# Second-layer Strassen pipeline: schedule of the residual loads, slot order of the right operand, and the hand-over from layer one

A Trainium2 kernel in raw Bass, reviewed for correctness before it was run.

## The reference

~~~python
import numpy as np
import jax
import jax.numpy as jnp
def _softmax(x, axis=-1):
    return jax.nn.softmax(x, axis=axis)
def _gelu(x):
    return jax.nn.gelu(x, approximate=True)
def _silu(x):
    return jax.nn.silu(x)
def _sigmoid(x):
    return jax.nn.sigmoid(x)
def _layernorm(x, axis=-1, eps=1e-05):
    m = jnp.mean(x, axis=axis, keepdims=True)
    v = jnp.var(x, axis=axis, keepdims=True)
    return (x - m) / jnp.sqrt(v + eps)
def _scatter_add(tgt, idx, src, axis=0):
    return tgt.at[idx].add(src)
def _segment_sum(src, seg, n):
    return jax.ops.segment_sum(src, seg, n)
kernel_name = 'mk_gnn_preln_d1_gnn_r8_fece94'
def setup_inputs(seed: int=0):
    np.random.seed(seed)
    _w = jnp.asarray
    def _rec_inputs():
        import jax
        import jax.numpy as jnp
        _gk = jax.random.key(seed)
        x = -6.415e-05 + 1 * jax.random.normal(jax.random.fold_in(_gk, 1), (1250, 1024), jnp.float32)
        _s = jax.random.randint(jax.random.fold_in(_gk, 2), (20000,), 0, 1250, jnp.int32)
        _d = jax.random.randint(jax.random.fold_in(_gk, 3), (20000,), 0, 1250, jnp.int32)
        _loop = jnp.arange(1250, dtype=jnp.int32)
        src = jnp.concatenate([_s, _d, _loop])
        dst = jnp.concatenate([_d, _s, _loop])
        _o = jnp.argsort(dst, stable=True)
        src = src[_o]
        dst = dst[_o]
        return (x, src, dst)
    x, src, dst = _rec_inputs()
    def _L0_gnn_setup():
        import jax, jax.numpy as jnp
        import numpy as np
        N_NODES = 1250
        N_EDGES = 10000
        D = 1024
        def _sage_sum(h, src, dst, Ws, Wn, b):
            h_neigh = jax.ops.segment_sum(h[src], dst, num_segments=N_NODES)
            return h @ Ws + h_neigh @ Wn + b
        key = jax.random.key(seed)
        ks = jax.random.split(key, 8)
        s = 1.0 / np.sqrt(D)
        x = jax.random.normal(ks[0], (N_NODES, D), dtype=jnp.float32)
        edge_index = jax.random.randint(ks[1], (2, N_EDGES), 0, N_NODES, dtype=jnp.int32)
        Ws1 = jax.random.normal(ks[2], (D, D), dtype=jnp.float32) * s
        Wn1 = jax.random.normal(ks[3], (D, D), dtype=jnp.float32) * s
        b1 = jnp.zeros((D,), dtype=jnp.float32)
        Ws2 = jax.random.normal(ks[4], (D, D), dtype=jnp.float32) * s
        Wn2 = jax.random.normal(ks[5], (D, D), dtype=jnp.float32) * s
        b2 = jnp.zeros((D,), dtype=jnp.float32)
        return {'x': x, 'edge_index': edge_index, 'Ws1': Ws1, 'Wn1': Wn1, 'b1': b1, 'Ws2': Ws2, 'Wn2': Wn2, 'b2': b2}
    _L0_gnn_all = _L0_gnn_setup()
    _L0_gnn_in = {k: v for k, v in _L0_gnn_all.items() if k in ('Ws1', 'Wn1', 'b1', 'Ws2', 'Wn2', 'b2')}
    del _L0_gnn_all
    return {'x': x, 'src': src, 'dst': dst, 'L0_gnn_Ws1': _L0_gnn_in['Ws1'], 'L0_gnn_Wn1': _L0_gnn_in['Wn1'], 'L0_gnn_b1': _L0_gnn_in['b1'], 'L0_gnn_Ws2': _L0_gnn_in['Ws2'], 'L0_gnn_Wn2': _L0_gnn_in['Wn2'], 'L0_gnn_b2': _L0_gnn_in['b2']}
def reference(x, src, dst, L0_gnn_Ws1, L0_gnn_Wn1, L0_gnn_b1, L0_gnn_Ws2, L0_gnn_Wn2, L0_gnn_b2):
    import jax
    import jax.numpy as jnp
    def _L0_gnn_ref(x, edge_index, Ws1, Wn1, b1, Ws2, Wn2, b2):
        import jax, jax.numpy as jnp
        import numpy as np
        N_NODES = 1250
        N_EDGES = 10000
        D = 1024
        def _sage_sum(h, src, dst, Ws, Wn, b):
            h_neigh = jax.ops.segment_sum(h[src], dst, num_segments=N_NODES)
            return h @ Ws + h_neigh @ Wn + b
        src, dst = (edge_index[0], edge_index[1])
        h = _sage_sum(x, src, dst, Ws1, Wn1, b1)
        h = _sage_sum(h, src, dst, Ws2, Wn2, b2)
        return h
    edge_index = jnp.stack([src, dst])
    h = jnp.maximum(_layernorm(x, axis=-1), 0.0)
    x = x + _L0_gnn_ref(h, edge_index, L0_gnn_Ws1, L0_gnn_Wn1, L0_gnn_b1, L0_gnn_Ws2, L0_gnn_Wn2, L0_gnn_b2)
    return x
_drawn_inputs = setup_inputs
def setup_inputs(seed=0):
    import zlib
    import numpy as np
    out = dict(_drawn_inputs(seed))
    spreads = {'L0_gnn_b1': (0.0, 0.8), 'L0_gnn_b2': (0.0, 0.8)}
    factors = {}
    for name, (base, spread) in spreads.items():
        noise = np.random.default_rng([zlib.crc32(name.encode()), seed]).standard_normal(out[name].shape)
        drawn = base * np.exp(spread * noise) if base else spread * noise
        out[name] = jnp.asarray(drawn.astype(out[name].dtype))
    for name, factor in factors.items():
        out[name] = (out[name] * factor).astype(out[name].dtype)
    return out
~~~

## The kernel before

This version deadlocked:

~~~text
DeadlockException: Deadlock detected!
simulate(): machine quiescent with 23 timeline(s) still parked — deadlock:
  core 0 I-1274: parked on SemWait { wait: SyncWait { sync_type: semaphore, id: 203, ant_name: Some("x2_in_0"), wait_mode: sem_ge_imm, wait_value: Some(160), wait_reg: None }, receive_overhead_ns: 35 }
  core 0 I-1276: parked on DeviceAcquire { device: Engine { engine: Pool, component: WAIT_STAGE }, role: OTHER, parts: DeviceParts { mask: 65535, mode: 0 } }
  core 0 I-1824: parked on SemWait { wait: SyncWait { sync_type: semaphore, id: 196, ant_name: Some("right_summed"), wait_mode: sem_ge_imm, wait_value: Some(14), wait_reg: None }, receive_overhead_ns: 8 }
  core 0 I-1826: parked on DeviceAcquire { device: Engine { engine: Activation, component: WAIT_STAGE }, role: OTHER, parts: DeviceParts { mask: 65535, mode: 0 } }
  core 0 I-1828: parked on DeviceAcquire { device: Engine { engine: Activation, component: WAIT_STAGE }, role: OTHER, parts: DeviceParts { mask: 65535, mode: 0 } }
  core 0 I-1830: parked on DeviceAcquire { device: Engine { engine: Activation, component: WAIT_STAGE }, role: OTHER, parts: DeviceParts { mask: 65535, mode: 0 } }
  core 0 I-1832: parked on DeviceAcquire { device: Engine { engine: Activation, component: WAIT_STAGE }, role: OTHER, parts: DeviceParts { mask: 65535, mode: 0 } }
  core 0 I-1834: parked on DeviceAcquire { device: Engine { engine: Activation, component: WAIT_STAGE }, role: OTHER, parts: DeviceParts { mask: 65535, mode: 0 } }
[cut]
~~~

Parts that the change does not touch are left out, as marked.

~~~python
import concourse.bass as bass
from concourse import mybir
from contextlib import ExitStack
F32 = mybir.dt.float32
F32R = mybir.dt.float32r
F16 = mybir.dt.float16
I32 = mybir.dt.int32
ALU = mybir.AluOpType
ACT = mybir.ActivationFunctionType
P = 128
N = 1250
D = 1024
E = 41250
KF = D // P
NT = -(-N // P)
LAST = N - (NT - 1) * P
NPAD = NT * P
HALF = D // 2
HI, LO = 0, 1
PRODUCTS = ((HI, HI), (HI, LO), (LO, HI))
CH = ((0, 416), (416, 416), (832, 418))
WIN = 16
NW = NPAD // WIN
WPT = P // WIN
ROW = 5
ROWX = 16
EROWS = E // ROW
SAMPLE = 3
EP = 125
EPP = E // EP
RPP = EPP // ROW
NSAMP = RPP // SAMPLE
KEY = WIN + 2
ANY = 8
NCOL = NT * WIN
GROUP = 3
NG = -(-NW // GROUP)
HOT = 4
NS = NW // 2
SPW = WPT // 2
SLAB_LAG = 6
EPS = 1e-5
EARLY = 8
LEAD, SPAN = 0, 80
LO_LAG = 8
HOT_AHEAD = 3
KB = KF // 2
MB = NT // 2
ROWS2 = MB * P
LEFT = {1: ((0, 0), (1, 1), ALU.add), 2: ((1, 0), (1, 1), ALU.add), 3: ((0, 0),), 4: ((1, 1),),
        5: ((0, 0), (0, 1), ALU.add), 6: ((1, 0), (0, 0), ALU.subtract), 7: ((0, 1), (1, 1), ALU.subtract)}
RIGHT = {1: ((0, 0), (1, 1), ALU.add), 2: ((0, 0),), 3: ((0, 1), (1, 1), ALU.subtract), 4: ((1, 0), (0, 0), ALU.subtract),
         5: ((1, 1),), 6: ((0, 0), (0, 1), ALU.add), 7: ((1, 0), (1, 1), ALU.add)}
TARGETS = {1: ((0, 0, ALU.add), (1, 1, ALU.add)), 2: ((1, 0, ALU.add), (1, 1, ALU.subtract)),
           3: ((0, 1, ALU.add), (1, 1, ALU.add)), 4: ((0, 0, ALU.add), (1, 0, ALU.add)),
           5: ((0, 0, ALU.subtract), (0, 1, ALU.add)), 6: ((1, 1, ALU.add),), 7: ((0, 0, ALU.add),)}
SEQUENCE = (("s", 3), ("s", 6), ("y", 7), ("s", 7), ("y", 4), ("s", 4), ("y", 1), ("s", 1), ("y", 5), ("s", 5),
            ("y", 2), ("s", 2), ("y", 3), ("y", 6))
STEPS = len(SEQUENCE) * KB
PARTIALS = len(SEQUENCE) * MB
BANKS2 = (6, 7, 0, 1, 2, 3, 4, 5)
RAW_SLOTS = 3
EARLY_RAW = KB
# ... lines 64 to 156 left out
def gnn_kernel(nc, x, src, dst, ws1, wn1, b1, ws2, wn2, b2, out):
    edge_rows = nc.dram_tensor("edge_rows", (EROWS + P + 3, ROWX), F16, kind="Internal").ap()
    y1_dram = nc.dram_tensor("y1_dram", (N, D), F32, kind="Internal").ap()
    ctx = ExitStack()
    with ctx:
# ... lines 162 to 164 left out
        def sem(name):
            return ctx.enter_context(nc.semaphore(name))
# ... lines 167 to 169 left out
        HT = at("HT", [P, 2, KF, NPAD], F32R, 0)
        AT = at("AT", [P, NT, NPAD], F32R, AT0)
        xin = at("xin", [P, NT, D], F32, AT0)
        hbuf = at("hbuf", [P, 2, D], F32, AT0 + NT * D * 4)
        W = at("W", [P, KF, 2, HALF], F32R, W0)
# ... lines 175 to 178 left out
        HOT_END = o
# ... lines 180 to 240 left out
        PS = ctx.enter_context(nc.psum_tensor("PS", [P, 8, 512], F32))
        PSF = PS[:, :, :].rearrange("p b n -> p (b n)")
# ... lines 243 to 262 left out
        left_summed = sem("left_summed"); left_hi = sem("left_hi"); left_lo = sem("left_lo")
        right_summed = sem("right_summed"); right_hi = sem("right_hi"); right_lo = sem("right_lo")
        step_done = sem("step_done"); tile_done = sem("tile_done")
        act_evicted = sem("act_evicted"); dve_evicted = sem("dve_evicted")
# ... lines 267 to 269 left out
        COUNT_BANKS = (4, 5)
        ACH = ((0, 4), (4, 4), (8, 2))
        CHBANK = ((0, 1, 2), (3, 4, 5))
# ... lines 273 to 284 left out
        def _(sp):
# ... lines 286 to 290 left out
            def load_w(m, half, k):
                sp.dma_start(W_raw[:, k, LO, :],
                             m[k * P:(k + 1) * P, half * HALF:(half + 1) * HALF]).then_inc(w_raw[k], 16)
            def load_x_tile(t):
# ... lines 295 to 332 left out
            def load_w_st(j):
                sp.dma_start(W_st_raw[:, LO, :, :],
                             ws1[:, j * P:(j + 1) * P].rearrange("(k p) c -> p k c", p=P)).then_inc(wst_in, 16)
            for what, n in sync_order():
# ... lines 337 to 353 left out
            for j in range(KF):
# ... lines 355 to 359 left out
                if j:
                    sp.wait_ge(h1_done, j)
                sp.dma_start(y_st_raw[:, LO, 0:NT - 1, :],
                             y1_dram[0:(NT - 1) * P, j * P:(j + 1) * P].rearrange("(s p) c -> p s c", p=P)).then_inc(yst_in, 16)
                sp.dma_start(y_st_raw[:LAST, LO, NT - 1, :],
                             y1_dram[(NT - 1) * P:N, j * P:(j + 1) * P]).then_inc(yst_in, 16)
            def quarter(n, which, to):
                what, m = SEQUENCE[n // KB]
                row, col = RIGHT[m][which]
                return sp.dma_start(to, (ws2 if what == "s" else wn2)[row * HALF + n % KB * P:row * HALF + (n % KB + 1) * P,
                                                                      col * HALF:(col + 1) * HALF])
            def load_right(n):
                if right_is_sum(n // KB):
                    r = right_sums(n)
                    if r < EARLY_RAW:
                        for which in range(2):
                            quarter(n, which, raw_early[:, r, which, :]).then_inc(raw_early_in[r], 16)
                    else:
                        if r >= EARLY_RAW + RAW_SLOTS:
                            sp.wait_ge(right_summed, r - RAW_SLOTS + 1)
                        elif r == EARLY_RAW + RAW_SLOTS - 1:
                            sp.wait_ge(h1_done, KF)
                        for which in range(2):
                            quarter(n, which, raw[:, (r - EARLY_RAW) % RAW_SLOTS, which, :]).then_inc(
                                raw_in[(r - EARLY_RAW) % RAW_SLOTS], 16)
                else:
                    wait_step(sp, n - KB)
                    quarter(n, 0, right_sum[:, n % KB, LO, :]).then_inc(right_in[n % KB], 16)
            def load_x(half, t):
                r = rows_of(t)
                sp.dma_start(s2[:r, t, half * HALF:(half + 1) * HALF],
                             x[t * P:t * P + r, half * HALF:(half + 1) * HALF]).then_inc(x2_in[half], 16)
            sp.wait_ge(wst_used, KF)
            for n in range(EARLY_RAW):
                load_right(n)
            for half in (1, 0):
                sp.dma_start(b2_sb[:, half, 1, :], b2[half * HALF:(half + 1) * HALF].partition_broadcast(P)).then_inc(b2_in, 16)
            for n in range(EARLY_RAW, EARLY_RAW + RAW_SLOTS - 1):
                load_right(n)
            for t in range(NT):
                load_x(1, t)
            for n in range(EARLY_RAW + RAW_SLOTS - 1, STEPS):
                load_right(n)
                if 2 * KB <= n < 2 * KB + NT:
                    load_x(0, n - 2 * KB)
            for half in range(2):
                for t in range(NT):
                    r = rows_of(t)
                    sp.wait_ge(out_ready, half * NT + t + 1)
                    sp.dma_start(out[t * P:t * P + r, half * HALF:(half + 1) * HALF],
                                 s2[:r, t, half * HALF:(half + 1) * HALF]).then_inc(out_saved, 16)
            sp.wait_ge(out_saved, 2 * NT * 16)
        @block.gpsimd
        def _(pool):
            nc.gpsimd.memset(unused[:, 5:6], 0.0).then_inc(warm, 1)
            nc.gpsimd.memset(minus_half[:, :], -0.5).then_inc(pool_self, 1)
            nc.gpsimd.memset(pad_row[:, :], -1.0).then_inc(setup, 1)
            nc.gpsimd.memset(edge_f16[:, :, 3 * ROW:ROWX], 0.0).then_inc(setup, 1)
            nc.gpsimd.iota(win_start[:, :], pattern=[[WIN, NW]], base=0, channel_multiplier=0,
                           allow_small_or_imprecise_dtypes=True).then_inc(setup, 1)
            nc.gpsimd.memset(unused[:, 0:1], 0.0).then_inc(hot_free, 2 * HOT)
            nc.gpsimd.memset(unused[:, 2:3], 0.0).then_inc(y1_freed, Y1_BANKS)
            nc.gpsimd.memset(unused[:, 3:4], 0.0).then_inc(h1_freed, 3 + 1)
            nc.gpsimd.memset(ident[:, :], 0.0).then_inc(pool_self, 1)
            pool.wait_ge(pool_self, 2)
            nc.gpsimd.affine_select(out=ident[:, :], in_=ident[:, :], compare_op=ALU.not_equal, fill=1.0,
                                    base=0, pattern=[[-1, P]], channel_multiplier=1).then_inc(setup, 1)
            nc.gpsimd.memset(ones_f16[:, :], 1.0).then_inc(setup, 1)
            nc.gpsimd.memset(ones[:, :], 1.0).then_inc(setup, 1)
            def w_low(n, k):
                pool.wait_ge(w_hi, n + 1)
                nc.gpsimd.tensor_tensor(W[:, k, LO, :], W_raw[:, k, LO, :], W[:, k, HI, :].bitcast(F32),
                                        ALU.subtract).then_inc(w_lo, 1)
            def scale_and_bias(t):
                r, m = rows_of(t), mv[:rows_of(t), t % 2, :]
                pool.wait_ge(var_ready, t + 1)
                if t >= 2:
                    pool.wait_ge(h_ready, t - 1)
                nc.gpsimd.tensor_tensor(norm[:r, t % 2, 1:2], m[:, 1:2], minus_half[:r, :], ALU.pow).then_inc(norm_self, 1)
                pool.wait_ge(norm_self, t + 1)
                nc.gpsimd.tensor_tensor(norm[:r, t % 2, 0:1], m[:, 0:1], norm[:r, t % 2, 1:2], ALU.mult).then_inc(norm_ready, 1)
            scale_and_bias(0)
            w_low(0, 0)
# ... lines 443 to 449 left out
            for t in range(3, NT):
                scale_and_bias(t)
                if t == 4:
                    nc.gpsimd.iota(iota_m[:, :, :], pattern=[[1, P], [0, 2]], base=0, channel_multiplier=0,
                                   allow_small_or_imprecise_dtypes=True).then_inc(iotas, 1)
                if t == 5:
                    nc.gpsimd.iota(iota_n[:, :, :], pattern=[[KEY, NT], [1, WIN], [0, 2]], base=0, channel_multiplier=0,
                                   allow_small_or_imprecise_dtypes=True).then_inc(iotas, 1)
            for a in range(NT):
# ... lines 459 to 463 left out
                def pairs(tile):
                    return tile[:, a * SPW:(a + 1) * SPW, :, :].rearrange("p u i e -> p u e i")
                nc.gpsimd.tensor_copy(pairs(pair_m), in_pairs(0))
                nc.gpsimd.tensor_tensor(place, place, win_start[:, a * WPT:(a + 1) * WPT].unsqueeze(2).to_broadcast([P, WPT, ROW]),
                                        ALU.subtract).then_inc(clipped, 1)
                pool.wait_ge(clipped, 2 * a + 1)
                nc.gpsimd.tensor_scalar(place, place, -1.0, float(WIN), ALU.max, ALU.min).then_inc(clipped, 1)
                pool.wait_ge(clipped, 2 * a + 2)
                nc.gpsimd.tensor_tensor(pairs(pair_key), in_pairs(1), in_pairs(2), ALU.add).then_inc(rebased, 1)
            pool.wait_ge(h1_done, 1)
            nc.gpsimd.memset(h1T[:, :, N:NPAD], 0.0).then_inc(h1_padded, 1)
            def add_bias(t):
                r = rows_of(t)
                pool.wait_ge(b2_in, 32)
                pool.wait_ge(x2_in[0], 16 * NT)
                nc.gpsimd.tensor_tensor(s2[:r, t, 0:HALF], s2[:r, t, 0:HALF], b2_sb[:r, 0, 1, :],
                                        ALU.add).then_inc(x2_biased[0], 1)
            pool.wait_ge(h1_padded, 1)
            for n in range(STEPS):
                (p, k), m = divmod(n, KB), SEQUENCE[n // KB][1]
                if n >= KB and (right_is_sum(p) or new_left(p) and left_is_sum(p)):
                    wait_step(pool, n - KB)
                if new_left(p) and left_is_sum(p):
                    a, b, op = LEFT[m]
                    pool.wait_ge(h1_freed, 1 + 3 + 3 * (KB if a[1] == b[1] == 0 else KF))
                    nc.gpsimd.tensor_tensor(left_sum[:, k, LO, :], h1_block(*a, k), h1_block(*b, k), op).then_inc(left_summed, 1)
                if right_is_sum(p):
                    r = right_sums(n)
                    if r < EARLY_RAW:
                        pool.wait_ge(raw_early_in[r], 32)
                        if r == 0:
                            pool.wait_ge(h1_done, KF)
                        pair = raw_early[:, r, :, :]
                    else:
                        pool.wait_ge(raw_in[(r - EARLY_RAW) % RAW_SLOTS], 32 * ((r - EARLY_RAW) // RAW_SLOTS + 1))
                        pair = raw[:, (r - EARLY_RAW) % RAW_SLOTS, :, :]
                    nc.gpsimd.tensor_tensor(right_sum[:, k, LO, :], pair[:, 0, :], pair[:, 1, :],
                                            RIGHT[m][2]).then_inc(right_summed, 1)
                if 3 * KB <= n < 3 * KB + NT:
                    add_bias(n - 3 * KB)
        @block.scalar
        def _(act):
            def w_high(n, k):
                act.wait_ge(w_raw[k], 16 * (n // KF + 1))
                nc.scalar.activation(W[:, k, HI, :], W_raw[:, k, LO, :], ACT.Copy).then_inc(w_hi, 1)
            def save_y1(i):
                r = rows_of(i % NT)
                act.wait_ge(y1_done, i + 1)
                if i >= 2:
                    act.wait_ge(y1_saved[i % 2], 16 * (i // 2))
                nc.scalar.activation(y1_out[:r, i % 2, :], PS[:r, BR1 + i % Y1_BANKS, :], ACT.Copy).then_inc(y1_freed, 1)
            def transposed_high(t):
                r, b = rows_of(t), 2 * (t % 2)
                act.wait_ge(h_turned, t + 1)
                nc.scalar.activation(HT[:, HI, :, t * P:t * P + r],
                                     PSF[:, b * 512:b * 512 + D].rearrange("p (k c) -> p k c", k=KF)[:, :, 0:r],
                                     ACT.Copy).then_inc(ht_hi, 1)
            def normalize(t):
                r = rows_of(t)
                act.wait_ge(norm_ready, t + 1)
                if t >= 2:
# ... lines 525 to 547 left out
            def w_st_high(j):
                act.wait_ge(wst_in, 16 * j + 16)
                nc.scalar.activation(W_st[:, HI, :, :], W_st_raw[:, LO, :, :], ACT.Copy).then_inc(wst_hi, 1)
            def save_counts(g):
                n = min(GROUP, NW - g * GROUP)
                act.wait_ge(hot_free, 2 * HOT + g * GROUP + n)
                nc.scalar.activation(
                    AT[:, :, g * GROUP * WIN:(g * GROUP + n) * WIN].rearrange("p c (w d) -> p c w d", w=n),
                    PS[:, COUNT_BANKS[g % 2], 0:n * NCOL].rearrange("p (w c d) -> p c w d", w=n, c=NT),
                    ACT.Copy, accum_out=degree[:, g:g + 1]).then_inc(counts_saved, 1)
            for what, n in scalar_order():
                if what == "slab":
# ... lines 560 to 568 left out
            with act.If(redo != 0):
                for t in range(NT):
# ... lines 571 to 573 left out
                    nc.scalar.activation(any_cols[:, :, :], PSF[:, 0:NT * P].rearrange("p (c d) -> p c d", c=NT),
                                         ACT.Copy).then_inc(g_saved, 1)
            def stationary_high(j):
                w_st_high(j)
                y_st_high(j)
            def y_st_high(j):
                act.wait_ge(yst_in, 32 * j + 32)
                nc.scalar.activation(y_st[:, HI, 0:NT - 1, :], y_st_raw[:, LO, 0:NT - 1, :], ACT.Copy).then_inc(yst_hi, 1)
                nc.scalar.activation(y_st[:LAST, HI, NT - 1, :], y_st_raw[:LAST, LO, NT - 1, :], ACT.Copy).then_inc(yst_hi, 1)
            def h1_save(j, parity):
                act.wait_ge(h1_done, j + 1)
                for c, (o_, w_) in enumerate(CH):
                    nc.scalar.activation(h1T[:, bass.ds(j, 1), o_:o_ + w_], PS[:, CHBANK[parity][c], 0:w_].unsqueeze(1),
                                         ACT.Identity, bias=b1_sb[:, bass.ds(j, 1)]).then_inc(h1_freed, 1)
            act.wait_ge(consts_in, 16)
# ... lines 589 to 595 left out
            def evict(p):
                for q, i, row, col, _, engine in evictions():
                    if q == p and engine == "ACT":
                        g = p * MB + i
                        act.wait_ge(tile_done, g + 1)
                        if (row, col) == (1, 1):
                            act.wait_ge(x2_biased[0], NT)
                        nc.scalar.activation(result("y", row, col, i), PS[:, BANKS2[g % 8], :], ACT.Copy).then_inc(act_evicted, 1)
            def y2_split_high(half, t):
                r = rows_of(t)
                act.wait_ge(left_summed, left_sums(10 if half == 0 else len(SEQUENCE) - 1))
                act.wait_ge(dve_evicted, writes_of("y", t // MB, half, t % MB)[-1][2])
                nc.scalar.activation(y2_high[:r, 1 - half, t, :], y2[:r, t, half * HALF:(half + 1) * HALF],
                                     ACT.Copy).then_inc(y2_hi, 1)
            act.wait_ge(h1_padded, 1)
            for n in range(STEPS):
                (p, k), m = divmod(n, KB), SEQUENCE[n // KB][1]
                if n == KB:
                    h1_save(KF - 1, 1)
                if new_left(p):
                    if left_is_sum(p):
                        act.wait_ge(left_summed, left_sums(p) - KB + k + 1)
                        whole = left_sum[:, k, LO, :]
                    else:
                        if n >= KB:
                            wait_step(act, n - KB)
                        act.wait_ge(h1_freed, 1 + 3 + 3 * (KF if n >= KB else KB))
                        whole = h1_block(*LEFT[m][0], k)
                    nc.scalar.activation(left[:, k, HI, :], whole, ACT.Copy).then_inc(left_hi, 1)
                if right_is_sum(p):
                    act.wait_ge(right_summed, right_sums(n) + 1)
                else:
                    act.wait_ge(right_in[k], 16 * right_copies(n))
                nc.scalar.activation(right[:, k, HI, :], right_sum[:, k, LO, :], ACT.Copy).then_inc(right_hi, 1)
                if k == 2 and n >= KB:
                    evict(p - 1)
                if 11 * KB <= n < 11 * KB + NT:
                    y2_split_high(0, n - 11 * KB)
            evict(len(SEQUENCE) - 1)
            for t in range(NT):
                y2_split_high(1, t)
        @block.vector
        def _(dve):
            count = [0]
            def chain(ins):
                ins.then_inc(dve_self, 1)
                count[0] += 1
                dve.wait_ge(dve_self, count[0])
            def statistics(t):
                r = rows_of(t)
                if t == 0:
                    dve.wait_ge(x_in_first, 16)
                    nc.vector.bn_stats(stats[:r, t % 2, 0, :], xin[:r, t, 0:HALF])
                dve.wait_ge(x_in_t[t], 16)
                if t >= 2:
                    dve.wait_ge(norm_ready, t - 1)
                if t:
                    nc.vector.bn_stats(stats[:r, t % 2, 0, :], xin[:r, t, 0:HALF])
# ... lines 654 to 657 left out
            def low_of_h(t):
                r, b = rows_of(t), 2 * (t % 2)
                dve.wait_ge(ht_hi, t + 1)
                nc.vector.tensor_tensor(
                    HT[:, LO, :, t * P:t * P + r],
                    PSF[:, b * 512:b * 512 + D].rearrange("p (k c) -> p k c", k=KF)[:, :, 0:r],
                    HT[:, HI, :, t * P:t * P + r].bitcast(F32), ALU.subtract).then_inc(ht_lo, 1)
            def cast_edges():
                dve.wait_ge(edges_in, 32)
# ... lines 667 to 683 left out
            def find_rows():
                dve.wait_ge(counted, 1)
                chain(nc.vector.tensor_scalar(row_f[:, :], PS[0:1, 5, 0:NW], float(SAMPLE), float(-SAMPLE), ALU.mult, ALU.add))
                chain(nc.vector.tensor_scalar(row_f[:, :], row_f[:, :], 0.0, None, ALU.max))
                nc.vector.tensor_copy(row_i[:, :], row_f[:, :]).then_inc(row_found, 1)
# ... lines 689 to 710 left out
            def w_low(n, k):
                dve.wait_ge(w_hi, n + 1)
                nc.vector.tensor_tensor(W[:, k, LO, :], W_raw[:, k, LO, :], W[:, k, HI, :].bitcast(F32),
                                        ALU.subtract).then_inc(w_lo, 1)
            for what, n in vector_order():
# ... lines 716 to 723 left out
            dve.wait_ge(check_summed, 1)
            chain(nc.vector.tensor_scalar(flag_f[0:1, 0:1], PS[0:1, 0, 0:1], float(E), None, ALU.not_equal))
            nc.vector.tensor_copy(flag[0:1, 0:1], flag_f[0:1, 0:1]).then_inc(flag_ready, 1)
            dve.wait_ge(flag_ready, 1)
            redo = dve.value_load(flag[0:1, 0:1], min_val=0, max_val=1)
            with dve.If(redo != 0):
# ... lines 730 to 734 left out
                for t in range(NT):
# ... lines 736 to 743 left out
                    dve.wait_ge(g_self, NT + 3 * t + 3)
                    with dve.Fori(0, RPP // 2) as pair:
                        for q in range(2 * ROW):
                            odd, i = divmod(q, ROW)
                            dve.wait_ge(g_free, pair * (2 * ROW) + (t * EPP + q + 1))
                            nc.vector.tensor_scalar(any_m[:EP, q % 2, :], iota_m[:EP, :, 0],
                                                    edges[:, bass.ds(pair * 2 + odd, 1), 0, i], None, ALU.is_equal)
                            nc.vector.tensor_scalar(any_n[:EP, q % 2, :], any_iota[:EP, :, :].rearrange("p c d -> p (c d)"),
                                                    any_key[:, bass.ds(pair * 2 + odd, 1), i], None, ALU.is_equal).then_inc(g_ready, 1)
            with dve.Fori(0, KF) as j:
                dve.wait_ge(wst_hi, j + 1)
                nc.vector.tensor_tensor(W_st[:, LO, :, :], W_st_raw[:, LO, :, :], W_st[:, HI, :, :].bitcast(F32),
                                        ALU.subtract).then_inc(wst_lo, 1)
                dve.wait_ge(yst_hi, 2 * j + 2)
                nc.vector.tensor_tensor(y_st[:, LO, 0:NT - 1, :], y_st_raw[:, LO, 0:NT - 1, :],
                                        y_st[:, HI, 0:NT - 1, :].bitcast(F32), ALU.subtract).then_inc(yst_lo, 1)
                nc.vector.tensor_tensor(y_st[:LAST, LO, NT - 1, :], y_st_raw[:LAST, LO, NT - 1, :],
                                        y_st[:LAST, HI, NT - 1, :].bitcast(F32), ALU.subtract).then_inc(yst_lo, 1)
            def add_bias(t):
                r = rows_of(t)
# ... lines 764 to 767 left out
            def evict(p):
                what = SEQUENCE[p][0]
                for q, i, row, col, op, engine in evictions():
                    if q == p and engine == "DVE":
# ... lines 772 to 774 left out
                        if earlier:
                            dve.wait_ge(dve_evicted if earlier[-1][1] == "DVE" else act_evicted, earlier[-1][2])
                        else:
                            dve.wait_ge(x2_biased[col], t + 1)
                        dve.wait_ge(tile_done, g + 1)
                        c = result(what, row, col, i)[:r, :]
                        nc.vector.tensor_tensor(c, c, PS[:r, BANKS2[g % 8], :], op).then_inc(dve_evicted, 1)
                        done[0] += 1
            def y2_split_low(half, t):
                r, c = rows_of(t), slice(half * HALF, (half + 1) * HALF)
                dve.wait_ge(y2_hi, half * NT + t + 1)
                nc.vector.tensor_tensor(y2_low[:r, t, c], y2[:r, t, c], y2_high[:r, 1 - half, t, :].bitcast(F32),
                                        ALU.subtract).then_inc(y2_lo, 1)
            for n in range(STEPS):
                (p, k), m = divmod(n, KB), SEQUENCE[n // KB][1]
                if n == KB - 1:
                    for t in range(NT):
                        add_bias(t)
                if new_left(p):
                    dve.wait_ge(left_hi, left_number(p, k) + 1)
                    whole = left_sum[:, k, LO, :] if left_is_sum(p) else h1_block(*LEFT[m][0], k)
                    nc.vector.tensor_tensor(left[:, k, LO, :], whole, left[:, k, HI, :].bitcast(F32),
                                            ALU.subtract).then_inc(left_lo, 1)
                dve.wait_ge(right_hi, n + 1)
                nc.vector.tensor_tensor(right[:, k, LO, :], right_sum[:, k, LO, :], right[:, k, HI, :].bitcast(F32),
                                        ALU.subtract).then_inc(right_lo, 1)
                if k == 2 and n >= KB:
                    evict(p - 1)
                if 11 * KB <= n < 11 * KB + NT:
                    y2_split_low(0, n - 11 * KB)
            evict(len(SEQUENCE) - 1)
            for t in range(NT):
                y2_split_low(1, t)
            for half in range(2):
                for t in range(NT):
                    g, r = PARTIALS + half * NT + t, rows_of(t)
                    c = s2[:r, t, half * HALF:(half + 1) * HALF]
                    dve.wait_ge(dve_evicted, done[0])
                    dve.wait_ge(tile_done, g + 1)
                    nc.vector.tensor_tensor(c, c, PS[:r, BANKS2[g % 8], :], ALU.add).then_inc(out_ready, 1)
        @block.tensor
        def _(pe):
            def count_window(w):
                g, col, (u, e) = group_of(w), w % GROUP * NCOL, divmod(w, 2)
                pe.wait_ge(hot_ready, u + 1)
                if w % GROUP == 0 and g >= 2:
                    pe.wait_ge(counts_saved, g - 1)
                for i in range(ROW):
                    ins = nc.tensor.matmul(PS[:, COUNT_BANKS[g % 2], col:col + NCOL], hot_m[:, u % HOT, i, :, e],
                                           hot_n[:, u % HOT, i, :, e], start=i == 0, stop=i == ROW - 1)
                ins.then_inc(hot_free, 1)
            def slab_products(bank, t, k, first, last):
                r = rows_of(t)
                for m, (a, b) in enumerate(PRODUCTS):
                    ins = nc.tensor.matmul(PS[:r, bank, :], HT[:, a, k, t * P:t * P + r], W[:, k, b, :],
                                           start=first and m == 0, stop=last and m == 2)
                return ins
            def y1_products(i, k, first, last):
                (half, t), bank = divmod(i, NT), BR1 + i % Y1_BANKS
# ... lines 834 to 836 left out
                if t == 0:
                    pe.wait_ge(w_lo, half * KF + k + 1)
                ins = slab_products(bank, t, k, first, last)
                if last:
                    ins.then_inc(y1_done, 1)
                elif t == NT - 1:
                    ins.then_inc(w_used, 1)
            pe.wait_ge(setup, 6)
            def transposes(t):
# ... lines 846 to 849 left out
                for k in range(KF):
                    c = 2 * (t % 2) * 512 + k * P
                    last = nc.tensor.transpose(PSF[:, c:c + r], hbuf[:r, t % 2, k * P:(k + 1) * P], ident[:r, :r])
                last.then_inc(h_turned, 1)
            transposes(0)
            for i in range(EARLY):
                for k in range(KF):
# ... lines 857 to 861 left out
                    if i == 1 and k == 1:
                        pe.wait_ge(sampled, 1)
                        for q in range(NSAMP):
                            ins = nc.tensor.matmul(PS[0:1, 5, 0:NW], ones_f16[:EP, :], samples[:, q, :],
                                                   start=q == 0, stop=q == NSAMP - 1)
                        ins.then_inc(counted, 1)
            pe.wait_ge(ht_lo, NT)
            for what, *rest in stage1_order():
# ... lines 870 to 875 left out
                else:
                    pe.wait_ge(check_ready, 1)
                    nc.tensor.matmul(PS[0:1, 0, 0:1], ones[:, :], check[:, :], start=True, stop=True).then_inc(check_summed, 1)
            pe.wait_ge(flag_ready, 1)
            redo = pe.value_load(flag[0:1, 0:1], min_val=0, max_val=1)
            with pe.If(redo != 0):
                for t in range(NT):
# ... lines 883 to 885 left out
                    for bank, (c, n) in enumerate(ACH):
                        nc.tensor.matmul(PS[:, bank, 0:n * P], zeros[:EP, :], any_n[:EP, 0, c * P:(c + n) * P], start=True, stop=False)
                    with pe.Fori(0, RPP // 2) as pair:
                        for q in range(2 * ROW):
                            pe.wait_ge(g_ready, pair * (2 * ROW) + (t * EPP + q + 1))
                            for bank, (c, n) in enumerate(ACH):
                                ins = nc.tensor.matmul(PS[:, bank, 0:n * P], any_m[:EP, q % 2, :],
                                                       any_n[:EP, q % 2, c * P:(c + n) * P], start=False, stop=False)
                            ins.then_inc(g_free, 1)
                    for bank, (c, n) in enumerate(ACH):
                        ins = nc.tensor.matmul(PS[:, bank, 0:n * P], zeros[:EP, :], any_iota[:EP, c:c + n, :],
                                               start=False, stop=True)
                    ins.then_inc(g_counts, 1)
                pe.wait_ge(g_written, 16 * NT)
            def feature_tile(j, parity, dt):
# ... lines 901 to 903 left out
                for k in range(KF):
                    for m, (a, b) in enumerate(PRODUCTS):
                        for c, (o_, w_) in enumerate(CH):
                            ins = nc.tensor.matmul(PS[:, banks[c], 0:w_], W_st[:, a, k, :], HT[:, b, k, o_:o_ + w_],
                                                   start=k == 0 and m == 0, stop=False)
                ins.then_inc(wst_used, 1)
                pe.wait_ge(yst_lo, j * 2 + 2)
                for s in range(NT):
                    r = rows_of(s)
                    for part in (HI, LO):
                        for c, (o_, w_) in enumerate(CH):
                            ins = nc.tensor.matmul(PS[:, banks[c], 0:w_], y_st[:r, part, s, :].bitcast(dt),
                                                   AT[:r, s, o_:o_ + w_].bitcast(dt),
                                                   start=False, stop=s == NT - 1 and part == LO)
                ins.then_inc(h1_done, 1)
            def bank_free(g):
                if g < 8:
                    if g >= 2:
                        pe.wait_ge(h1_freed, 1 + 3 + 3 * (KF if BANKS2[g] > 2 else KF - 1))
                elif g - 8 < PARTIALS:
                    pe.wait_ge(act_evicted, evicted("ACT", g - 8))
                    pe.wait_ge(dve_evicted, evicted("DVE", g - 8))
                else:
                    pe.wait_ge(out_ready, g - 8 - PARTIALS + 1)
            def partial_products(p):
                for k in range(KB):
                    pe.wait_ge(left_lo, left_number(p, k) + 1)
                    pe.wait_ge(right_lo, p * KB + k + 1)
                    for i in range(MB):
                        g = p * MB + i
                        if k == 0:
                            bank_free(g)
                        for j, (a, b) in enumerate(PRODUCTS):
                            ins = nc.tensor.matmul(PS[:, BANKS2[g % 8], :], left[:, k, a, i * P:(i + 1) * P], right[:, k, b, :],
                                                   start=k == 0 and j == 0, stop=k == KB - 1 and j == 2)
                        if k == KB - 1:
                            ins.then_inc(tile_done, 1)
                    if k < KB - 1:
                        ins.then_inc(step_done, 1)
            def neighbours(half, t, dt):
                g = PARTIALS + half * NT + t
                bank_free(g)
                for s in range(NT):
                    r = rows_of(s)
                    if t == 0:
                        pe.wait_ge(y2_lo, half * NT + s + 1)
                    for part in (HI, LO):
                        y = y2_high[:r, 1 - half, s, :] if part == HI else y2_low[:r, s, half * HALF:(half + 1) * HALF]
                        ins = nc.tensor.matmul(PS[:rows_of(t), BANKS2[g % 8], :],
                                               AT[:r, s, t * P:t * P + rows_of(t)].bitcast(dt), y.bitcast(dt),
                                               start=s == 0 and part == HI, stop=s == NT - 1 and part == LO)
                ins.then_inc(tile_done, 1)
            for want, dt in ((0, F32R), (1, F32)):
                with pe.If(redo == want):
                    with pe.Fori(0, KF // 2) as q:
                        for parity in range(2):
                            feature_tile(q * 2 + parity, parity, dt)
                    for p in range(len(SEQUENCE)):
# ... lines 962 to 965 left out
def kernel(x, src, dst, L0_gnn_Ws1, L0_gnn_Wn1, L0_gnn_b1, L0_gnn_Ws2, L0_gnn_Wn2, L0_gnn_b2):
# ... lines 967 to 971 left out
    for name, a in (("x", x), ("src", src), ("dst", dst), ("ws1", L0_gnn_Ws1), ("wn1", L0_gnn_Wn1), ("b1", L0_gnn_b1),
# ... lines 973 to 975 left out
        args.append(nc.dram_tensor(name + "_in", a.shape, mybir.dt.from_np(a.dtype), kind="ExternalInput").ap())
    args.append(nc.dram_tensor("out_0", (N, D), F32, kind="ExternalOutput").ap())
# ... lines 978 to 981 left out
~~~

## The change

The residual's first column half is now loaded in one burst, right after `load_right(7)` and before the later right-operand loads that depend on the Pool engine's progress, so the Pool bias additions find all ten tiles. The four slots of `right` and `right_sum` are filled and consumed in descending order on every engine. Slot 0, which shares bytes with a layer-one buffer, is then written last. The Pool engine can therefore form the first three right sums while the last feature tile is still running, and waits for `h1_done` only before the fourth.

~~~diff
--- before.py
+++ after.py
@@ -383,9 +383,9 @@
                             quarter(n, which, raw[:, (r - EARLY_RAW) % RAW_SLOTS, which, :]).then_inc(
                                 raw_in[(r - EARLY_RAW) % RAW_SLOTS], 16)
                 else:
                     wait_step(sp, n - KB)
-                    quarter(n, 0, right_sum[:, n % KB, LO, :]).then_inc(right_in[n % KB], 16)
+                    quarter(n, 0, right_sum[:, KB - 1 - n % KB, LO, :]).then_inc(right_in[n % KB], 16)
             def load_x(half, t):
                 r = rows_of(t)
                 sp.dma_start(s2[:r, t, half * HALF:(half + 1) * HALF],
                              x[t * P:t * P + r, half * HALF:(half + 1) * HALF]).then_inc(x2_in[half], 16)
@@ -399,10 +399,11 @@
             for t in range(NT):
                 load_x(1, t)
             for n in range(EARLY_RAW + RAW_SLOTS - 1, STEPS):
                 load_right(n)
-                if 2 * KB <= n < 2 * KB + NT:
-                    load_x(0, n - 2 * KB)
+                if n == 2 * KB - 1:
+                    for t in range(NT):
+                        load_x(0, t)
             for half in range(2):
                 for t in range(NT):
                     r = rows_of(t)
                     sp.wait_ge(out_ready, half * NT + t + 1)
@@ -490,15 +491,15 @@
                 if right_is_sum(p):
                     r = right_sums(n)
                     if r < EARLY_RAW:
                         pool.wait_ge(raw_early_in[r], 32)
-                        if r == 0:
+                        if r == KB - 1:
                             pool.wait_ge(h1_done, KF)
                         pair = raw_early[:, r, :, :]
                     else:
                         pool.wait_ge(raw_in[(r - EARLY_RAW) % RAW_SLOTS], 32 * ((r - EARLY_RAW) // RAW_SLOTS + 1))
                         pair = raw[:, (r - EARLY_RAW) % RAW_SLOTS, :, :]
-                    nc.gpsimd.tensor_tensor(right_sum[:, k, LO, :], pair[:, 0, :], pair[:, 1, :],
+                    nc.gpsimd.tensor_tensor(right_sum[:, KB - 1 - k, LO, :], pair[:, 0, :], pair[:, 1, :],
                                             RIGHT[m][2]).then_inc(right_summed, 1)
                 if 3 * KB <= n < 3 * KB + NT:
                     add_bias(n - 3 * KB)
         @block.scalar
@@ -625,9 +626,9 @@
                 if right_is_sum(p):
                     act.wait_ge(right_summed, right_sums(n) + 1)
                 else:
                     act.wait_ge(right_in[k], 16 * right_copies(n))
-                nc.scalar.activation(right[:, k, HI, :], right_sum[:, k, LO, :], ACT.Copy).then_inc(right_hi, 1)
+                nc.scalar.activation(right[:, KB - 1 - k, HI, :], right_sum[:, KB - 1 - k, LO, :], ACT.Copy).then_inc(right_hi, 1)
                 if k == 2 and n >= KB:
                     evict(p - 1)
                 if 11 * KB <= n < 11 * KB + NT:
                     y2_split_high(0, n - 11 * KB)
@@ -795,9 +796,9 @@
                     whole = left_sum[:, k, LO, :] if left_is_sum(p) else h1_block(*LEFT[m][0], k)
                     nc.vector.tensor_tensor(left[:, k, LO, :], whole, left[:, k, HI, :].bitcast(F32),
                                             ALU.subtract).then_inc(left_lo, 1)
                 dve.wait_ge(right_hi, n + 1)
-                nc.vector.tensor_tensor(right[:, k, LO, :], right_sum[:, k, LO, :], right[:, k, HI, :].bitcast(F32),
+                nc.vector.tensor_tensor(right[:, KB - 1 - k, LO, :], right_sum[:, KB - 1 - k, LO, :], right[:, KB - 1 - k, HI, :].bitcast(F32),
                                         ALU.subtract).then_inc(right_lo, 1)
                 if k == 2 and n >= KB:
                     evict(p - 1)
                 if 11 * KB <= n < 11 * KB + NT:
@@ -933,9 +934,9 @@
                         g = p * MB + i
                         if k == 0:
                             bank_free(g)
                         for j, (a, b) in enumerate(PRODUCTS):
-                            ins = nc.tensor.matmul(PS[:, BANKS2[g % 8], :], left[:, k, a, i * P:(i + 1) * P], right[:, k, b, :],
+                            ins = nc.tensor.matmul(PS[:, BANKS2[g % 8], :], left[:, k, a, i * P:(i + 1) * P], right[:, KB - 1 - k, b, :],
                                                    start=k == 0 and j == 0, stop=k == KB - 1 and j == 2)
                         if k == KB - 1:
                             ins.then_inc(tile_done, 1)
                     if k < KB - 1:
~~~

## The check

The check is the build for the chip, then a run in the instruction-level simulator with its race detector on. The run must end, and the outputs must be finite and agree with the reference within bounds. The ways it can end:

A. it passes
B. a data race: two accesses to the same memory (SBUF, PSUM or DRAM) that nothing orders, a PSUM bank conflict among them
C. a semaphore race: a wait that different increments can meet, or an increment or clear that is not ordered with a wait and can change what the wait sees
D. deadlock or hang: instructions wait on each other for ever, whether the build finds the cycle, the simulator stops, or the run times out
E. NaN or inf turns up in an output or on the way
F. wrong values: finite, but they differ from the reference by more than the check allows
G. a read of memory that was never written or still holds another tile's data, or an access out of bounds
H. the build refuses the kernel: no space, an operand or instruction that the hardware rules do not allow, or a check of the builder such as low-precision accumulation
I. the chip stops the program with an error

## The review, before the run

**The old deadlock.** `add_bias(0)` runs on Pool at n = 12 and waits for `x2_in[0]` ≥ 160, which is ten loads. SP used to issue those at n = 8..17. `load_right(16)` needs `right_summed` ≥ 14, but Pool had stopped at 13.

All ten now follow `load_right(7)`. There r = 7, so SP waits for `right_summed` ≥ 5. Pool reaches that at n = 4 with nothing but `wait_step(0)`, `h1_freed` ≥ 16 and raw slot 0. The SP loop starts at n = 6, so `n == 2 * KB - 1` is hit once. 10 × 16 = 160 matches the wait, and waiting for the full total on a shared DMA semaphore is sound.

**Other cycles.**
- Pool's wait at r = 3 needs `h1_done` = 8. PE gets there from `yst_lo` and earlier bank releases, all ahead of the step loop in ACT and DVE order.
- ACT calls `h1_save(KF - 1, 1)` at n = 4. Its n = 3 wait, `right_summed` ≥ 4, does not need that save.
- PE needs `h1_freed` ≥ 25 for banks 0–2 (4 + 21) and 28 for banks 3–5. The latter is met at ACT n = 4, before PE needs g = 5.
- g = 8 needs `evict(0)`, which runs at n = 6 and needs only p = 0 steps.
- DVE `evict(3)` at n = 18 needs `x2_biased[0]` ≥ 5, and Pool gives the fifth at n = 16.

**Slot reversal.** Every visible user maps k to `KB - 1 - k`: the SP copy, the Pool sum, the ACT high part, all three DVE operands and the PE moving operand. `left` keeps k, so the contraction blocks still pair. `right_in[k]` stays indexed by k on both sides. Step n reuses the slot of step n − 4, which `wait_step(n - KB)` covers through Pool or SP.

**Residual buffer.** `load_x(1, t)` already writes the other half of `s2` after `wst_used` ≥ 8, before `h1_done` is full, so `s2` appears to lie in dead layer-one memory. Half 0 now arrives after `right_summed` ≥ 5, when all four `raw_early` pairs have been read. Pool writes it only after 160, and DVE reads it only after `x2_biased[0]`. `b2_sb` seems to share the (1,1) block of `y2`; ACT's `act.wait_ge(x2_biased[0], NT)` guards that block.

**Least trusted: the moved `pool.wait_ge(h1_done, KF)`.** Formerly `right_summed` ≥ 1 implied that the last feature tile was finished. Now slots 3, 2 and 1 can be written by Pool (low), ACT (high) and DVE (low, in place) while PE still reads `y_st` for tile 7. They are ordered only after `wst_used` = 8, which covers `HT` and `W_st` but not `y_st`. The change is right only if `y_st` reaches no further than slot 0 of `right`.

The addresses are in omitted lines. A right slot is 2 × 512 × 4 = 4096 bytes and `y_st` is 2 × 10 × 128 × 4 = 10240. Raw slot 2 also waits for `h1_done`, so it probably covers 4096 bytes of `y_st`. If `right` followed `raw` without a gap, the remaining 6144 bytes would cover slot 0 and the high half of slot 1. ACT would then write slot 1 at n = 2 in a race with PE. A gap of 2048 bytes, or another placement, removes this. Reversing the order so that exactly slot 0 comes last suggests that the overlap was computed from the real offsets, but no visible line proves it.

`left` keeps its explicit `h1_freed` ≥ 16 wait for n < 4, a wait meant to run before layer one ends. Its slots 1–3 do lose the incidental ordering.

**Numerics and legality.** The arithmetic, dtypes, shapes and PSUM groups are unchanged; only slot positions move. No new uninitialised read appears.

A 0.66, B 0.19, C 0.02, D 0.05, E 0.01, F 0.04, G 0.01, H 0.01, I 0.01

Forecast: A

## The result

The version failed with a data race.

~~~text
PsumBankConflict: PSUM bank conflict (core 0): DVE READ(PS) and the earlier Activation READ(PS) both use PSUM bank 2, partitions 0-31, and nothing orders them: the earlier instruction is Activation instruction #177 and engine DVE is only synchronized with Activation instructions through #176. Two engines may not access one 2048-byte PSUM bank within the same 32-partition quadrant at the same time, reads included and whether or not their bytes overlap (here partitions 0-127 on Activation and 0-127 on DVE): the bank is one single-ported RAM per partition and the hardware does not arbitrate. On trn2 the NEFF runs to completion and NRT reports TRAINIUM_NC_ERROR_TYPE_PSUM_COLLISION (NRT_EXEC_COMPLETED_WITH_ERR, code 1004), a colliding read can return corrupted data and a colliding Activation or DVE write is mostly dropped; measured for every pairing of a PE write, an Activation read or write and a DVE read or write in one block, clean across quadrants and across banks. Order the two with a semaphore wait, or put them on different banks. (neuron-cc's scheduler fences such pairs, in a pass concourse does not run; Tile serializes the accesses to each PSUM bank.)
Prior Instruction I-1866 : ACT Activation wait:S[tile_done]>=21 out=[dt.float32@y2_90_set+5120:[[10240, 128], [1, 512]]] in=[dt.float32@PS_set+1024:[[4096, 128], [1, 512]], 0, 1, 0] func=ActivationFunctionType.Copy  update:S[act_evicted]++1
Current Instruction I-4496 : DVE TensorTensor wait:S[tile_done]>=21 out=[dt.float32@y2_90_set:[[10240, 128], [1, 512]]] in=[dt.float32@y2_90_set:[[10240, 128], [1, 512]], dt.float32@PS_set+1024:[[4096, 128], [1, 512]]] op=AluOpType.add  update:S[dve_evicted]++1
~~~

## The repair

A later version passed the same check. Against the failing version:

~~~diff
--- before.py
+++ after.py
@@ -772,18 +772,19 @@
                     if q == p and engine == "DVE":
                         g, t = p * MB + i, row * MB + i
                         r = rows_of(t) if what == "s" else P
                         earlier = [w for w in writes_of(what, row, col, i) if w[0] < p]
                         if earlier:
                             dve.wait_ge(dve_evicted if earlier[-1][1] == "DVE" else act_evicted, earlier[-1][2])
                         else:
                             dve.wait_ge(x2_biased[col], t + 1)
                         dve.wait_ge(tile_done, g + 1)
+                        dve.wait_ge(act_evicted, evicted("ACT", g))
                         c = result(what, row, col, i)[:r, :]
                         nc.vector.tensor_tensor(c, c, PS[:r, BANKS2[g % 8], :], op).then_inc(dve_evicted, 1)
                         done[0] += 1
             def y2_split_low(half, t):
                 r, c = rows_of(t), slice(half * HALF, (half + 1) * HALF)
                 dve.wait_ge(y2_hi, half * NT + t + 1)
                 nc.vector.tensor_tensor(y2_low[:r, t, c], y2[:r, t, c], y2_high[:r, 1 - half, t, :].bitcast(F32),
                                         ALU.subtract).then_inc(y2_lo, 1)
             for n in range(STEPS):
~~~

## Why

The fault is in the two `evict` routines, which the change did not touch. ACT reads a finished product tile after `act.wait_ge(tile_done, g + 1)`. DVE reads one after `dve.wait_ge(tile_done, g + 1)`. When one tile has a target on each engine, both are released by the same increment and both read the same bank, `PS[..., BANKS2[g % 8], :]`.

The message identifies the tile. A wait of `tile_done` >= 21 means g = 20. With MB = 5, that is p = 4, i = 0, and `SEQUENCE[4]` is `("y", 4)`. `BANKS2[20 % 8]` is `BANKS2[4]` = 2, which agrees with `PS_set+1024`, since 1024 = 2 × 512.

`TARGETS[4]` is `(0, 0, ALU.add), (1, 0, ALU.add)`. The ACT output `y2_90_set+5120` is 5 × 1024, so row tile 5, block (1, 0). The DVE output at offset 0 is block (0, 0). The outputs are disjoint, so the only conflict is over the PSUM bank.

This is the first product that needs both engines. ACT evicts with `ACT.Copy`, which overwrites, so it can take only the first write of a block. DVE accumulates with `tensor_tensor(c, c, ...)`. Block (0, 0) of `y` was already written by `("y", 7)` at p = 2, so DVE adds to it. Block (1, 0) gets its first write at p = 4, so ACT copies it. The earlier "s" products accumulate onto `s2`, and `("y", 7)` has a single target.

DVE's other wait in `evict`, the one under `if earlier:`, covers only an earlier product's write. Nothing makes it wait for ACT's read of the current tile. Both engines call `evict(4)` at n = 22, where p = 5 and k = 2. On ACT the `right_hi` copy of that step directly precedes the first eviction, and DVE has just waited for `right_hi` >= 23. That fits "only synchronized with Activation instructions through #176" against #177, one instruction short.

The gap was already in the deadlocked version. There ACT was parked on `right_summed` >= 14. The first four products all use right sums, so that is n = 13, before either engine could evict p = 4. Moving the residual loads let the run reach the gap; neither the reversed slots nor the moved `h1_done` wait causes it.

The repair is one line, `dve.wait_ge(act_evicted, evicted("ACT", g))`. PE's `bank_free` uses the same helper to learn that ACT has finished with a tile, so DVE now starts its read only after ACT's read of tile g is complete. That is a real order, not merely a quieter check. In `evict`, ACT waits for `tile_done` and, on block (1, 1), for `x2_biased[0]`, not for DVE's read of the same tile. The run passed, so the new wait closed no cycle.

The same line also covers later products with one first write and one accumulation. By `TARGETS` these should be `("y", 1)` and `("y", 5)`. That is counted from the tables; the checker stopped at the first tile, and the body of `evictions()`, which picks the engines, is not printed.

The repair leaves the slot order and the moved `h1_done` wait alone. The passing run therefore shows that the detector finds no race in them.

## On a chip

It can do harm. The Trainium skill's PSUM page reports that a ScalarE read overlapping a VectorE read of the same bank and quadrant raises `PSUM_COLLISION`, ends the run with status 1004 and mostly gives the colliding readers wrong data. Whether the two reads would overlap in a given execution depends on timing that no run here shows.

## The review in hindsight

The miss shows at the line "The arithmetic, dtypes, shapes and PSUM groups are unchanged; only slot positions move." The line is true, but the review asked nothing about which engines read one bank in that unchanged code, although the deadlocked version had stopped at n = 13 and never evicted p = 4. The review looked at `evict(0)` and `evict(3)`, both "s" products that accumulate onto `s2`, and only for deadlock; it did not step on to `evict(4)`.

The printed code was enough to raise the suspicion. In both printed `evict` bodies the one wait about the tile being read is `tile_done`, and both read the same `BANKS2[g % 8]`. `TARGETS[4]` has two targets, one of them already written by `("y", 7)`. ACT can only copy and DVE accumulates.

The 0.19 on B was for a different place, `y_st` against the `right` slots. The repaired version keeps those lines and passed, so that doubt did not come true. The account of the old deadlock and its cure was right: the failing run got past it to the evictions of p = 4.

## What to carry to other kernels

When a change removes a deadlock, the old run says nothing about the code after its stopping point, so review that code as new even where the diff leaves it alone. For each PSUM bank, list every engine that reads it, not only the writer and the next writer: two readers on different engines released by one increment are not ordered by it, and ScalarE and VectorE reads of one bank and quadrant conflict. Where work is split between engines by a table, walk the whole table and check each entry that gives one tile to both.
